# Interleaving the high and low halves of the expert weights and biases into wider matmuls with a two-step combine, and moving the last block's softmax exponentials to the Scalar engine

A Trainium2 kernel in raw Bass, reviewed for correctness before it was run.

## The reference

~~~python
import numpy as np
import jax
import jax.numpy as jnp
def _softmax(x, axis=-1):
    return jax.nn.softmax(x, axis=axis)
def _gelu(x):
    return jax.nn.gelu(x, approximate=True)
def _silu(x):
    return jax.nn.silu(x)
def _sigmoid(x):
    return jax.nn.sigmoid(x)
def _layernorm(x, axis=-1, eps=1e-05):
    m = jnp.mean(x, axis=axis, keepdims=True)
    v = jnp.var(x, axis=axis, keepdims=True)
    return (x - m) / jnp.sqrt(v + eps)
def _scatter_add(tgt, idx, src, axis=0):
    return tgt.at[idx].add(src)
def _segment_sum(src, seg, n):
    return jax.ops.segment_sum(src, seg, n)
kernel_name = 'mk_adj_ffn_d1_adj_r2_488191'
def setup_inputs(seed: int=0):
    np.random.seed(seed)
    _w = jnp.asarray
    def _rec_inputs():
        import jax
        import jax.numpy as jnp
        _gk = jax.random.key(seed)
        x = -0.0005207 + 1.001 * jax.random.normal(jax.random.fold_in(_gk, 1), (8192, 128), jnp.float32)
        _a = jax.random.bernoulli(jax.random.fold_in(_gk, 2), 0.000488281, (8192, 8192))
        _a = jnp.logical_or(_a, jnp.eye(8192, dtype=bool))
        _af = _a.astype(jnp.float32)
        _af = _af / jnp.maximum(_af.sum(-1, keepdims=True), 1.0)
        adj = _af
        return (x, adj)
    x, adj = _rec_inputs()
    def _L0_gnn_setup():
        import jax, jax.numpy as jnp
        import numpy as np
        N = 4096
        IN_DIM = 128
        OUT_DIM = 128
        key = jax.random.key(seed)
        k1, k2, k3 = jax.random.split(key, 3)
        features = jax.random.normal(k1, (N, IN_DIM), dtype=jnp.float32)
        A = jax.random.uniform(k2, (N, N), dtype=jnp.float32)
        A = A / jnp.sum(A, axis=-1, keepdims=True)
        weight = jax.random.normal(k3, (IN_DIM * 2, OUT_DIM), dtype=jnp.float32) * np.sqrt(6.0 / (IN_DIM * 2 + OUT_DIM))
        bias = jnp.zeros((OUT_DIM,), dtype=jnp.float32)
        return {'features': features, 'A': A, 'weight': weight, 'bias': bias}
    _L0_gnn_all = _L0_gnn_setup()
    _L0_gnn_in = {k: v for k, v in _L0_gnn_all.items() if k in ('weight', 'bias')}
    del _L0_gnn_all
    def _L0_ffn_setup():
        import jax, jax.numpy as jnp
        import numpy as np
        C = 128
        HID = 512
        E = 8
        TEMP = 1.0
        key = jax.random.key(seed)
        ks = jax.random.split(key, 7)
        x = jax.random.normal(ks[0], (8, 8192, C), dtype=jnp.float32)
        W1 = jax.random.normal(ks[1], (C, HID), dtype=jnp.float32) * 0.02
        b1 = jnp.zeros((HID,), dtype=jnp.float32)
        Wg = jax.random.normal(ks[2], (HID, E), dtype=jnp.float32) * 0.02
        bg = jnp.zeros((E,), dtype=jnp.float32)
        Wd = jax.random.normal(ks[3], (E, HID, C), dtype=jnp.float32) * 0.02
        bd = jnp.zeros((E, C), dtype=jnp.float32)
        return {'x': x, 'W1': W1, 'b1': b1, 'Wg': Wg, 'bg': bg, 'Wd': Wd, 'bd': bd}
    _L0_ffn_all = _L0_ffn_setup()
    _L0_ffn_in = {k: v for k, v in _L0_ffn_all.items() if k in ('W1', 'b1', 'Wg', 'bg', 'Wd', 'bd')}
    del _L0_ffn_all
    return {'x': x, 'adj': adj, 'L0_gnn_weight': _L0_gnn_in['weight'], 'L0_gnn_bias': _L0_gnn_in['bias'], 'L0_ffn_W1': _L0_ffn_in['W1'], 'L0_ffn_b1': _L0_ffn_in['b1'], 'L0_ffn_Wg': _L0_ffn_in['Wg'], 'L0_ffn_bg': _L0_ffn_in['bg'], 'L0_ffn_Wd': _L0_ffn_in['Wd'], 'L0_ffn_bd': _L0_ffn_in['bd']}
def reference(x, adj, L0_gnn_weight, L0_gnn_bias, L0_ffn_W1, L0_ffn_b1, L0_ffn_Wg, L0_ffn_bg, L0_ffn_Wd, L0_ffn_bd):
    import jax
    import jax.numpy as jnp
    def _L0_gnn_ref(features, A, weight, bias):
        import jax, jax.numpy as jnp
        import numpy as np
        N = 4096
        IN_DIM = 128
        OUT_DIM = 128
        agg_feats = jnp.matmul(A, features)
        cat_feats = jnp.concatenate([features, agg_feats], axis=-1)
        out = jnp.einsum('nd,df->nf', cat_feats, weight)
        return jax.nn.relu(out + bias)
    def _L0_ffn_ref(x, W1, b1, Wg, bg, Wd, bd):
        import jax, jax.numpy as jnp
        import numpy as np
        C = 128
        HID = 512
        E = 8
        TEMP = 1.0
        orig_shape = x.shape
        xf = x.reshape(-1, orig_shape[-1])
        H = jax.nn.gelu(xf @ W1 + b1, approximate=False)
        probs = jax.nn.softmax((H @ Wg + bg) / TEMP, axis=-1)
        assign = jnp.argmax(probs, axis=-1)
        out = jnp.zeros_like(xf)
        for e in range(Wd.shape[0]):
            y = H @ Wd[e] + bd[e]
            sel = (assign == e)[:, None]
            out = out + jnp.where(sel, probs[:, e:e + 1] * y, 0.0)
        return out.reshape(orig_shape)
    x = x + _L0_gnn_ref(_layernorm(x, axis=-1), adj, L0_gnn_weight, L0_gnn_bias)
    x = x + _L0_ffn_ref(_layernorm(x, axis=-1)[None], L0_ffn_W1, L0_ffn_b1, L0_ffn_Wg, L0_ffn_bg, L0_ffn_Wd, L0_ffn_bd)[0]
    return x
_drawn_inputs = setup_inputs
def setup_inputs(seed=0):
    import zlib
    import numpy as np
    out = dict(_drawn_inputs(seed))
    spreads = {'L0_gnn_bias': (0.0, 0.1),
     'L0_ffn_b1': (0.0, 0.8),
     'L0_ffn_bg': (0.0, 0.628),
     'L0_ffn_bd': (0.0, 0.8)}
    factors = {'L0_ffn_W1': 7.651, 'L0_ffn_Wg': 7.237, 'L0_ffn_Wd': 8.0}
    for name, (base, spread) in spreads.items():
        noise = np.random.default_rng([zlib.crc32(name.encode()), seed]).standard_normal(out[name].shape)
        drawn = base * np.exp(spread * noise) if base else spread * noise
        out[name] = jnp.asarray(drawn.astype(out[name].dtype))
    for name, factor in factors.items():
        out[name] = (out[name] * factor).astype(out[name].dtype)
    return out
~~~

## The kernel before

This version passed the check below.

Parts that the change does not touch are left out, as marked.

~~~python
from contextlib import ExitStack
import concourse.bass as bass
from concourse import mybir
F32 = mybir.dt.float32
F32R = mybir.dt.float32r
BF16 = mybir.dt.bfloat16
I32 = mybir.dt.int32
U32 = mybir.dt.uint32
ALU = mybir.AluOpType
ACT = mybir.ActivationFunctionType
AX_X = mybir.AxisListType.X
P = 128
N = 8192
D = 128
HID = 512
E = 8
BT = 4
BN = BT * P
NB = N // BN
KH = HID // P
G = 4
NC = N // P // G
RAW = 4
HC = 2
GH = G // HC
NH = NC * HC
HL = 4
XS = 4
REGION = N + P
ROW = D + 4
DUMMY = E * REGION
MAXT = N // P + E
assert MAXT % 12 == 0
PAIRS = MAXT // 2
EPS = 1e-5
RING = 6
C_ID, C_TRI, C_ONE = 0, P, 2 * P
C_IOTA = 3 * P
C_BASE = C_IOTA + E
C_HALF = C_BASE + E + 1
C_E = C_HALF + BT
C_P = C_E + BT * E
C_J = C_P + 1
C_ROW0 = C_J + MAXT
C_LEN = C_ROW0 + P
def kernel_body(nc, x, adj, w12, gnn_b, w1, b1, wg, bg, wd, bd, consts, tokens, out):
    with ExitStack() as ctx:
        def sb(name, shape, dt=F32, stack=ctx):
            return stack.enter_context(nc.sbuf_tensor(name, shape, dt))
        def sem(name):
            return ctx.enter_context(nc.semaphore(name))
        buckets = nc.dram_tensor("buckets", [DUMMY + P, ROW], F32, kind="Internal").ap()
        ps = ctx.enter_context(nc.psum_tensor("ps", [P, 8, 512], F32))
        AGG, TB, HB, GB, ZB = 0, 2, 3, 5, (6, 3)
# ... lines 55 to 104 left out
        one.close()
        two = ctx
        wdraw = sb("wdraw", [P, KH * E * D], F32, two)
        rows2 = sb("rows2", [P, RING, 2, ROW], F32, two)
        tail0 = sb("tail0", [P, 2, 2 * D], F32, two)
        nt = sb("nt", [P, E], F32, two)
        cnt = sb("cnt", [P, E], I32, two)
        cnt2 = sb("cnt2", [P, E], I32, two)
        end = sb("end", [P, E], F32, two)
        past = sb("past", [P, MAXT, E], F32, two)
        pastn = sb("pastn", [P, MAXT, E], F32, two)
        ej = sb("ej", [P, MAXT], F32, two)
        sj = sb("sj", [P, MAXT], F32, two)
        used = sb("used", [P, MAXT], F32, two)
        rj = sb("rj", [P, MAXT], F32, two)
        tab = sb("tab", [P, 2, MAXT], I32, two)
        fill = sb("fill", [P, (RAW * G * BN - KH * E * D - RING * 2 * ROW - 4 * D - 4 * E
                               - 2 * MAXT * E - 6 * MAXT)], F32, two)
        wdh = sb("wdh", [P, KH, E * D], F32R, two)
        wdl = sb("wdl", [P, KH, E * D], F32R, two)
        bdb = sb("bdb", [P, E * D], F32, two)
        xh2 = sb("xh2", [P, 2, 2 * P], F32R, two)
        xl2 = sb("xl2", [P, 2, 2 * P], F32R, two)
        hid2 = sb("hid2", [P, KH, 2 * P], F32, two)
        hh = sb("hh", [P, 2, KH, 2 * P], F32R, two)
        hl = sb("hl", [P, 2, KH, 2 * P], F32R, two)
        ids = sb("ids", [P, 2, 2], U32, two)
        bdh = sb("bdh", [P, E * D], F32R, two)
        bdl = sb("bdl", [P, E * D], F32R, two)
        pick0 = sb("pick0", [P, P], F32R, two)
        o2 = sb("o2", [P, 2, 2, D], F32, two)
        raw_in = [sem(f"raw_in{s}") for s in range(RAW)]
        xg_in = [sem(f"xg_in{s}") for s in range(XS)]
        cst_in, w12_in, gb_in, w1_in, w_in = sem("cst_in"), sem("w12_in"), sem("gb_in"), sem("w1_in"), sem("w_in")
        cast_done, w1h_done, w1l_done, pad_done = sem("cast_done"), sem("w1h_done"), sem("w1l_done"), sem("pad_done")
        hi_done, lo_done, part_done = sem("hi_done"), sem("lo_done"), sem("part_done")
        bn_done, parts_done, var_done = sem("bn_done"), sem("parts_done"), sem("var_done")
        ve_done, rs_done = sem("ve_done"), sem("rs_done")
        nm_done, xn_done, xnt_done = sem("nm_done"), sem("xn_done"), sem("xnt_done")
        turned_done, zu_done, zh_done, zl_done = sem("turned_done"), sem("zu_done"), sem("zh_done"), sem("zl_done")
        agt_done, ag_turned, pre_done, x2_done = sem("agt_done"), sem("ag_turned"), sem("pre_done"), sem("x2_done")
        xh_done, xl_done, h_done, gelu_done = sem("xh_done"), sem("xl_done"), sem("h_done"), sem("gelu_done")
        gate_done, lg_done, mx_done, df_done = sem("gate_done"), sem("lg_done"), sem("mx_done"), sem("df_done")
        ex_done, less_done, cand_done, first_done = sem("ex_done"), sem("less_done"), sem("cand_done"), sem("first_done")
        oh_done, sum_done, prob_done, count_done = sem("oh_done"), sem("sum_done"), sem("prob_done"), sem("count_done")
        at_done, pick_done, slotf_done, slot_done = sem("at_done"), sem("pick_done"), sem("slotf_done"), sem("slot_done")
        run_done, scattered = sem("run_done"), sem("scattered")
        padslot_done, padded, step_done, tab_done = sem("padslot_done"), sem("padded"), sem("step_done"), sem("tab_done")
        wd_in, bd_in, wdh_done, wdl_done = sem("wd_in"), sem("bd_in"), sem("wdh_done"), sem("wdl_done")
        rows_in = [sem(f"rows_in{s}") for s in range(RING)]
        n2_done, t2_done, xh2_done, xl2_done = sem("n2_done"), sem("t2_done"), sem("xh2_done"), sem("xl2_done")
        h2_done, gelu2_done, hh_done, hl_done = sem("h2_done"), sem("gelu2_done"), sem("hh_done"), sem("hl_done")
        y_done, out_done = sem("y_done"), sem("out_done")
        bdh_done, bdl_done, pick_in = sem("bdh_done"), sem("bdl_done"), sem("pick_in")
        o_done = [sem(f"o_done{s}") for s in range(RING)]
        stored = [sem("stored0"), sem("stored1")]
        def ln_index(q):
            return q + NC
        def pad_regions(eng, experts):
            for e in experts:
                r = eng.value_load(padslot[0:1, e:e + 1], min_val=0, max_val=DUMMY)
                eng.dma_start(buckets[bass.ds(r, P), :], padrows[:]).then_inc(padded, 16)
        block = ctx.enter_context(nc.Block())
        @block.sync
        def _(sp):
            def load_x(slot_, g, nth):
                sp.dma_start(xg[:, slot_, :], x[bass.ds(g * P, P), :]).then_inc(xg_in[slot_], 16)
            def load_chunk(b, c):
                if not (isinstance(b, int) and b == 0 and c < RAW):
                    sp.wait_ge(lo_done, b * NH + (c - RAW + 1) * HC)
                sp.dma_start(raw[:, c % RAW, :, :].rearrange("p h n -> p (h n)"), adj[bass.ds((b * NC + c) * P, P), :]).then_inc(raw_in[c % RAW], 16)
            load_x(0, 0, 0)
            sp.dma_start(cst[:], consts).then_inc(cst_in, 16)
# ... lines 178 to 206 left out
            sp.wait_ge(lo_done, NB * NH)
            sp.dma_start(wdraw[:], wd).then_inc(wd_in, 16)
            sp.wait_ge(part_done, NB * NH)
            sp.dma_start(bdb[:], bd.partition_broadcast(P)).then_inc(bd_in, 16)
            def load_rows(k, nth, i):
                for t in range(2):
                    r = sp.value_load(tab[0:1, 0, bass.ds(i * 2 + t, 1)], min_val=0, max_val=DUMMY)
                    sp.dma_start(rows2[:, k, t, :], buckets[bass.ds(r, P), :]).then_inc(rows_in[k], 16)
            sp.wait_ge(pad_done, 1)
            sp.wait_ge(padslot_done, 1)
# ... lines 217 to 227 left out
        def _(act):
            def split_hi(b, c):
                act.wait_ge(raw_in[c % RAW], (b * (NC // RAW) + c // RAW + 1) * 16)
                for h in range(HC):
                    j = c * HC + h
                    if not (isinstance(b, int) and b == 0 and j < HL):
                        act.wait_ge(part_done, b * NH + (j - HL + 1))
                    act.copy(hi[:, j % HL, :], raw[:, c % RAW, h, :]).then_inc(hi_done, 1)
            def start_apply(g):
                act.wait_ge(nm_done, g + 1)
                if g >= 2:
                    act.wait_ge(xnt_done, g - 1)
                for t in range(BT):
                    last = act.activation(xn[:, g % 2, t, :], xg[:, g % XS, t * D:(t + 1) * D], ACT.Identity,
                                          bias=nm[:, g % 2, t:t + 1], scale=rs[:, g % 2, t:t + 1])
                last.then_inc(xn_done, 1)
            def turned_copy(g):
                act.wait_ge(xnt_done, g + 1)
                if g >= 1:
                    act.wait_ge(zu_done, g)
                act.copy(turned[:], ps[:, TB, :]).then_inc(turned_done, 1)
            def z_hi(g):
                act.wait_ge(zu_done, g + 1)
# ... lines 251 to 275 left out
            act.wait_ge(w1_in, 16)
            act.copy(w1h[:], w1raw).then_inc(w1h_done, 1)
            act.wait_ge(w_in, 16 * 4)
            def aggregate_copy(q, s):
                act.wait_ge(part_done, q * NH + NH)
                act.copy(turned[:], ps[:, AGG + s, :]).then_inc(agt_done, 1)
            def ln_hi(q):
                act.wait_ge(xnt_done, ln_index(q) + 1)
                act.copy(xh[:], ps[:, TB, :]).then_inc(xh_done, 1)
            def gelu(q, h):
                act.wait_ge(h_done, q * KH + (h + 1))
                act.activation(hid[:, h, :], ps[:, HB + h % 2, :], ACT.Gelu, bias=b1c[:, h:h + 1]).then_inc(gelu_done, 1)
            def behind(q, s, c):
                if c == 1:
                    aggregate_copy(q, s)
                if c == 9:
                    ln_hi(q)
                if c == 12:
                    gelu(q, 0)
                    gelu(q, 1)
                if c == 14:
                    gelu(q, 2)
                    gelu(q, 3)
            def body(b, s):
                for c in range(NC):
                    behind(b - 1, 1 - s, c)
                    split_hi(b, c)
            body(1, 1)
            with act.Fori(1, NB // 2) as i:
                body(i * 2, 0)
                body(i * 2 + 1, 1)
            for c in range(NC):
                behind(NB - 1, (NB - 1) % 2, c)
            act.wait_ge(padslot_done, 1)
            pad_regions(act, range(E // 2, E))
            act.wait_ge(wd_in, 16)
            act.wait_ge(part_done, NB * NH)
            act.copy(wdh[:].rearrange("p k n -> p (k n)"), wdraw[:]).then_inc(wdh_done, 1)
            act.wait_ge(bd_in, 16)
            act.copy(bdh[:], bdb[:]).then_inc(bdh_done, 1)
            act.copy(pick0[:], cst[:, C_ROW0:C_ROW0 + P]).then_inc(pick_in, 1)
            def ln_hi2(i, s):
                act.wait_ge(t2_done, i + 1)
                act.copy(xh2[:, s, :], ps[:, T2B + s, 0:2 * P]).then_inc(xh2_done, 1)
            def hidden_hi(i, s):
                act.wait_ge(h2_done, i + 1)
                if not (isinstance(i, int) and i == 0):
                    act.wait_ge(hl_done, i)
                for h in range(KH):
                    act.activation(hid2[:, h, :], ps[:, H2B + 2 * s + h // 2, (h % 2) * 2 * P:(h % 2 + 1) * 2 * P],
                                   ACT.Gelu, bias=b1c[:, h:h + 1]).then_inc(gelu2_done, 1)
                act.wait_ge(gelu2_done, i * KH + KH)
                if not (isinstance(i, int) and i < 2):
                    act.wait_ge(y_done, i - 1)
                act.copy(hh[:, s, :, :], hid2[:]).then_inc(hh_done, 1)
            ln_hi2(0, 0)
            ln_hi2(1, 1)
            hidden_hi(0, 0)
# ... lines 334 to 344 left out
        def _(dve):
# ... lines 346 to 349 left out
            def split_lo(b, c):
                for h in range(HC):
                    j = c * HC + h
                    dve.wait_ge(hi_done, b * NH + (j + 1))
                    nc.vector.tensor_tensor(lo[:, j % HL, :], raw[:, c % RAW, h, :], hi[:, j % HL, :].bitcast(F32),
                                            ALU.subtract).then_inc(lo_done, 1)
            def ln_stats(n, tile, v=0):
                for t in range(BT):
                    last = nc.vector.bn_stats(st[:, t, :], tile(t))
                last.then_inc(bn_done, 1)
                dve.wait_ge(bn_done, n + 1)
                nc.vector.tensor_tensor(ms[:, v, :], st[:, :, 1], st[:, :, 4], ALU.add)
                nc.vector.tensor_tensor(md[:], st[:, :, 1], st[:, :, 4], ALU.subtract)
                nc.vector.tensor_tensor(vs[:], st[:, :, 2], st[:, :, 5], ALU.add).then_inc(parts_done, 1)
                dve.wait_ge(parts_done, n + 1)
                nc.vector.scalar_tensor_tensor(out=md[:], in0=md[:], scalar=0.25, in1=md[:],
                                               op0=ALU.mult, op1=ALU.mult)
                nc.vector.tensor_scalar(vs[:], vs[:], 1.0 / D, EPS, ALU.mult, ALU.add).then_inc(var_done, 1)
                dve.wait_ge(var_done, n + 1)
                nc.vector.tensor_tensor(ve[:], md[:], vs[:], ALU.add).then_inc(ve_done, 1)
            def ln_scalars(n, v=0):
                dve.wait_ge(rs_done, n + 1)
                nc.vector.scalar_tensor_tensor(out=nm[:, v, :], in0=ms[:, v, :], scalar=-0.5, in1=rs[:, v, :],
                                               op0=ALU.mult, op1=ALU.mult).then_inc(nm_done, 1)
            def ln_apply(n, tile):
                ln_scalars(n)
                dve.wait_ge(nm_done, n + 1)
                for t in range(BT):
                    last = nc.vector.tensor_scalar(xn[:, 0, t, :], tile(t), rs[:, 0, t:t + 1], nm[:, 0, t:t + 1],
                                                   ALU.mult, ALU.add)
                last.then_inc(xn_done, 1)
            def x_tile(g):
                return lambda t: xg[:, g % XS, t * D:(t + 1) * D]
# ... lines 383 to 385 left out
            def z_lo(g):
# ... lines 387 to 393 left out
                nc.vector.tensor_tensor(zl[:, sl].rearrange("p (t d) -> p t d", t=BT), zu[:, 1::2, :],
                                        zh[:, sl].bitcast(F32).rearrange("p (t d) -> p t d", t=BT),
                                        ALU.subtract).then_inc(zl_done, 1)
            start_stats(0)
            ln_scalars(0, 0)
# ... lines 399 to 414 left out
            dve.wait_ge(w1h_done, 1)
            nc.vector.tensor_tensor(w1l[:], w1raw, w1h[:].bitcast(F32), ALU.subtract).then_inc(w1l_done, 1)
            def residual(q, s):
                dve.wait_ge(ag_turned, q + 1)
                nc.vector.tensor_tensor(pre[:], ps[:, TB, :], u[:, bass.ds(q * BN, BN)], ALU.add).then_inc(pre_done, 1)
                if isinstance(q, int):
                    dve.wait_ge(xg_in[s], 16 * (NC // XS + q // 2 + 1))
# ... lines 422 to 424 left out
                nc.vector.scalar_tensor_tensor(out=rows[:, s, :, 0:D], in0=pre[:].rearrange("p (t d) -> p t d", t=BT),
                                               scalar=0.0, in1=xg[:, s, :].rearrange("p (t d) -> p t d", t=BT),
                                               op0=ALU.max, op1=ALU.add).then_inc(x2_done, 1)
            def x2_tile(s):
                return lambda t: rows[:, s, t, 0:D]
            def ln_lo(q, s):
                dve.wait_ge(xh_done, q + 1)
                nc.vector.tensor_tensor(xl[:], ps[:, TB, :], xh[:].bitcast(F32), ALU.subtract).then_inc(xl_done, 1)
            def row_scalars(q, s):
                nc.vector.tensor_copy(rows[:, s, :, D], rs[:, 0, :])
# ... lines 435 to 447 left out
            def route(r, s, c):
                four = ps[:, GB, 0:BT * E].rearrange("p (t e) -> p t e", t=BT)
                iota = cst[:, C_IOTA:C_IOTA + E].unsqueeze(1).to_broadcast([P, BT, E])
                if c == 0:
                    dve.wait_ge(w_in, 16 * 4)
                    dve.wait_ge(gate_done, r + 1)
                    nc.vector.tensor_tensor(lg[:], four, bgb[:].unsqueeze(1).to_broadcast([P, BT, E]),
                                            ALU.add).then_inc(lg_done, 1)
                if c == 1:
                    dve.wait_ge(lg_done, r + 1)
                    nc.vector.tensor_reduce(mx[:], lg[:], AX_X, ALU.max).then_inc(mx_done, 1)
                    dve.wait_ge(mx_done, r + 1)
                    nc.vector.tensor_tensor(df[:], lg[:], mx[:].unsqueeze(2).to_broadcast([P, BT, E]),
                                            ALU.subtract).then_inc(df_done, 1)
                if c == 2:
                    dve.wait_ge(df_done, r + 1)
                    nc.vector.tensor_scalar(cand[:], df[:], 0.0, float(E), ALU.is_lt, ALU.mult).then_inc(less_done, 1)
                    dve.wait_ge(less_done, r + 1)
                    nc.vector.tensor_tensor(cand[:], cand[:], iota, ALU.add).then_inc(cand_done, 1)
                    dve.wait_ge(cand_done, r + 1)
                    nc.vector.tensor_reduce(first[:], cand[:], AX_X, ALU.min).then_inc(first_done, 1)
                if c == 3:
                    dve.wait_ge(first_done, r + 1)
                    nc.vector.tensor_tensor(oh[:], iota, first[:].unsqueeze(2).to_broadcast([P, BT, E]),
                                            ALU.is_equal).then_inc(oh_done, 1)
                if c == 6:
                    dve.wait_ge(ex_done, r + 1)
                    nc.vector.tensor_reduce(sm[:], ex[:], AX_X, ALU.add).then_inc(sum_done, 1)
                    dve.wait_ge(sum_done, r + 1)
                    nc.vector.reciprocal(rows[:, s, :, D + 2], sm[:]).then_inc(prob_done, 1)
                if c == 8:
                    dve.wait_ge(count_done, r + 1)
                    nc.vector.tensor_tensor(place[:], four, run[:, 0:E].unsqueeze(1).to_broadcast([P, BT, E]),
                                            ALU.add).then_inc(at_done, 1)
                    nc.vector.tensor_copy(rows[:, s, :, D + 3].bitcast(I32), tok[:, bass.ds(r * BT, BT)])
                if c == 9:
                    dve.wait_ge(at_done, r + 1)
                    nc.vector.tensor_tensor(place[:], place[:], oh[:], ALU.mult).then_inc(pick_done, 1)
                    nc.vector.tensor_tensor(run[:, 0:E], run[:, 0:E], ps[:, GB, BT * E:(BT + 1) * E],
                                            ALU.add).then_inc(run_done, 1)
                    dve.wait_ge(pick_done, r + 1)
                    nc.vector.tensor_reduce(slotf[:], place[:], AX_X, ALU.add).then_inc(slotf_done, 1)
                    dve.wait_ge(slotf_done, r + 1)
                    nc.vector.tensor_copy(slot[:, s, :], slotf[:]).then_inc(slot_done, 1)
            def body(b, s, xcount, routed=True):
                for c in range(NC):
                    behind(b - 1, 1 - s, c, xcount)
# ... lines 495 to 509 left out
            steps = [0]
            def then(ins):
                ins.then_inc(step_done, 1)
                steps[0] += 1
                dve.wait_ge(step_done, steps[0])
            dve.wait_ge(lo_done, NB * NH)
            then(nc.vector.tensor_tensor(nt[:], run[:, 0:E], cst[:, C_BASE:C_BASE + E], ALU.subtract))
            then(nc.vector.tensor_scalar(cnt[:], nt[:], float(P - 1), None, ALU.add))
            then(nc.vector.tensor_scalar(cnt2[:], cnt[:], 7, None, ALU.arith_shift_right))
            then(nc.vector.tensor_copy(nt[:], cnt2[:]))
            then(nc.vector.tensor_copy(end[:, 0:1], nt[:, 0:1]))
            for e in range(1, E):
                then(nc.vector.tensor_tensor(end[:, e:e + 1], end[:, e - 1:e], nt[:, e:e + 1], ALU.add))
            js = cst[:, C_J:C_J + MAXT]
            then(nc.vector.tensor_tensor(past[:], js.unsqueeze(2).to_broadcast([P, MAXT, E]),
                                         end[:].unsqueeze(1).to_broadcast([P, MAXT, E]), ALU.is_ge))
            nc.vector.tensor_reduce(ej[:], past[:], AX_X, ALU.add)
            then(nc.vector.tensor_tensor(pastn[:], past[:], nt[:].unsqueeze(1).to_broadcast([P, MAXT, E]), ALU.mult))
            then(nc.vector.tensor_reduce(sj[:], pastn[:], AX_X, ALU.add))
            nc.vector.tensor_scalar(used[:], ej[:], float(E), float(P), ALU.is_lt, ALU.mult)
            then(nc.vector.tensor_tensor(sj[:], js, sj[:], ALU.subtract))
            then(nc.vector.tensor_tensor(sj[:], sj[:], used[:], ALU.mult))
            then(nc.vector.scalar_tensor_tensor(out=rj[:], in0=ej[:], scalar=float(REGION), in1=sj[:],
                                                op0=ALU.mult, op1=ALU.add))
            nc.vector.tensor_copy(tab[:, 0, :], rj[:])
            then(nc.vector.tensor_scalar(ej[:], ej[:], float(E - 1), float(D), ALU.min, ALU.mult))
            nc.vector.tensor_copy(tab[:, 1, :], ej[:]).then_inc(tab_done, 1)
            dve.wait_ge(wdh_done, 1)
            nc.vector.tensor_tensor(wdl[:].rearrange("p k n -> p (k n)"), wdraw[:],
                                    wdh[:].bitcast(F32).rearrange("p k n -> p (k n)"), ALU.subtract).then_inc(wdl_done, 1)
            def normalise2(i, k, rcount):
                dve.wait_ge(rows_in[k], rcount)
                if not (isinstance(i, int) and i < 2):
                    dve.wait_ge(t2_done, i - 1)
                for t in range(2):
                    last = nc.vector.tensor_scalar(tail0[:, k % 2, t * D:(t + 1) * D], rows2[:, k, t, 0:D],
                                                   rows2[:, k, t, D:D + 1], rows2[:, k, t, D + 1:D + 2],
                                                   ALU.mult, ALU.add)
                last.then_inc(n2_done, 1)
            def ln_lo2(i, s):
                dve.wait_ge(xh2_done, i + 1)
                nc.vector.tensor_tensor(xl2[:, s, :], ps[:, T2B + s, 0:2 * P], xh2[:, s, :].bitcast(F32),
                                        ALU.subtract).then_inc(xl2_done, 1)
            def hidden_lo(i, s):
                dve.wait_ge(hh_done, i + 1)
                nc.vector.tensor_tensor(hl[:, s, :, :], hid2[:], hh[:, s, :, :].bitcast(F32),
                                        ALU.subtract).then_inc(hl_done, 1)
            def combine(i, k, ocount):
                s = k % 2
                dve.wait_ge(y_done, i + 1)
                if ocount is not None:
                    dve.wait_ge(stored[s], ocount)
                for t in range(2):
                    last = nc.vector.scalar_tensor_tensor(out=o2[:, s, t, :], in0=ps[:, YB + s, t * D:(t + 1) * D],
                                                          scalar=rows2[:, k, t, D + 2:D + 3],
                                                          in1=rows2[:, k, t, 0:D], op0=ALU.mult, op1=ALU.add)
                last.then_inc(out_done, 1)
                nc.vector.tensor_copy(ids[:, s, :], rows2[:, k, :, D + 3].bitcast(U32)).then_inc(o_done[k], 1)
            dve.wait_ge(bdh_done, 1)
            nc.vector.tensor_tensor(bdl[:], bdb[:], bdh[:].bitcast(F32), ALU.subtract).then_inc(bdl_done, 1)
            normalise2(0, 0, 32)
            normalise2(1, 1, 32)
            ln_lo2(0, 0)
            normalise2(2, 2, 32)
            ln_lo2(1, 1)
            hidden_lo(0, 0)
            def steps2(i, r, k, c_ok=True, n_ok=True, t_ok=True, h_ok=True, ocount=None):
                if t_ok:
                    ln_lo2(i + 2, k % 2)
                if n_ok:
                    normalise2(i + 3, (k + 3) % RING, (r + (k + 3) // RING + 1) * 32)
                if c_ok:
                    combine(i - 1, (k - 1) % RING, ocount)
                if h_ok:
                    hidden_lo(i + 1, (k + 1) % 2)
            def o_count(r, k):
                return r * (32 * RING // 2) + 32 * ((k - 3) // 2 + 1)
            for k in range(RING):
# ... lines 588 to 598 left out
        def _(pool):
            def rstd(n, v=0):
                pool.wait_ge(ve_done, n + 1)
                nc.gpsimd.tensor_tensor(rs[:, v, :], ve[:], cst[:, C_HALF:C_HALF + BT], ALU.pow).then_inc(rs_done, 1)
            def exps(r):
                pool.wait_ge(df_done, r + 1)
                nc.gpsimd.tensor_tensor(ex[:].rearrange("p t e -> p (t e)"), cst[:, C_E:C_E + BT * E],
                                        df[:].rearrange("p t e -> p (t e)"), ALU.pow).then_inc(ex_done, 1)
            def scatter(r, s):
                pool.wait_ge(cst_in, 16)
                pool.wait_ge(slot_done, r + 1)
                pool.wait_ge(prob_done, r + 1)
                for t in range(BT):
                    nc.gpsimd.indirect_dma_start(
                        out=buckets, out_offset=bass.IndirectOffsetOnAxis(ap=slot[:, s, t:t + 1], axis=0),
                        in_=rows[:, s, t, :], in_offset=None).then_inc(scattered, 16)
            nc.gpsimd.memset(padrows[:, 0:D + 3], 0.0)
            nc.gpsimd.memset(padrows[:, D + 3:ROW].bitcast(I32), N).then_inc(pad_done, 1)
            pool.wait_ge(cst_in, 16)
            for g in range(NC):
                if g >= 2:
                    pool.wait_ge(xn_done, g - 1)
                rstd(g, g % 2)
            rstd(ln_index(0))
            with pool.Fori(1, NB // 2) as i:
                for s in range(2):
                    r = i * 2 + (s - 2)
                    exps(r)
                    rstd(ln_index(r + 1))
                    scatter(r, s)
            exps(NB - 2)
            rstd(ln_index(NB - 1))
            scatter(NB - 2, 0)
            exps(NB - 1)
            scatter(NB - 1, 1)
            def store(r, k):
                pool.wait_ge(cst_in, 16)
                pool.wait_ge(o_done[k], r)
                for t in range(2):
                    nc.gpsimd.indirect_dma_start(
                        out=out, out_offset=bass.IndirectOffsetOnAxis(
                            ap=ids[:, k % 2, t:t + 1], axis=0),
                        in_=o2[:, k % 2, t, :], in_offset=None,
                        bounds_check=N - 1, oob_is_err=False).then_inc(stored[k % 2], 16)
            with pool.Fori(1, PAIRS // RING + 1) as i:
                for k in range(RING):
                    store(i, k)
            pool.wait_ge(stored[0], 16 * PAIRS)
            pool.wait_ge(stored[1], 16 * PAIRS)
        @block.tensor
        def _(pe):
            def split_product(dst, ah, al, bh, bl, start, stop):
                nc.tensor.matmul(dst, ah, bh, start=start, stop=False)
                nc.tensor.matmul(dst, ah, bl, start=False, stop=False)
                return nc.tensor.matmul(dst, al, bh, start=False, stop=stop)
            def chunk(b, s, c):
                for j in range(c * HC, (c + 1) * HC):
                    pe.wait_ge(lo_done, b * NH + (j + 1))
                    for g in range(GH):
                        k = j * GH + g
                        zs, ns = slice(k * P, (k + 1) * P), slice(g * BN, (g + 1) * BN)
                        last = split_product(ps[:, AGG + s, :], zh[:, zs], zl[:, zs], hi[:, j % HL, ns],
                                             lo[:, j % HL, ns], start=(k == 0), stop=(k == G * NC - 1))
                    last.then_inc(part_done, 1)
            def turn_norm(n, v=0):
                pe.wait_ge(xn_done, n + 1)
                for t in range(BT):
                    last = nc.tensor.transpose(ps[:, TB, t * P:(t + 1) * P], xn[:, v, t, :], ident)
                last.then_inc(xnt_done, 1)
            def z_and_u(g):
                pe.wait_ge(turned_done, g + 1)
                if g >= 2:
                    pe.wait_ge(zl_done, g - 1)
                for t in range(BT):
                    last = nc.tensor.matmul(ps[:, ZB[g % 2] + t // 2, (t % 2) * 2 * D:(t % 2 + 1) * 2 * D],
                                            turned[:, t * P:(t + 1) * P], w12s[:], start=True, stop=True)
                last.then_inc(zu_done, 1)
            pe.wait_ge(cst_in, 16)
            turn_norm(0, 0)
# ... lines 678 to 692 left out
            def behind(q, s, c):
                if c == 2:
                    pe.wait_ge(agt_done, q + 1)
                    for t in range(BT):
                        last = nc.tensor.transpose(ps[:, TB, t * P:(t + 1) * P], turned[:, t * P:(t + 1) * P], ident)
                    last.then_inc(ag_turned, 1)
                if c == 7:
                    turn_norm(ln_index(q))
                if c in (10, 12):
                    for h in range(c - 10, c - 8):
                        pe.wait_ge(xl_done, q + 1)
                        if c == 12:
                            pe.wait_ge(gelu_done, q * KH + (h - 1))
                        hs = slice(h * P, (h + 1) * P)
                        split_product(ps[:, HB + h % 2, :], w1h[:, hs], w1l[:, hs], xh[:], xl[:],
                                      start=True, stop=True).then_inc(h_done, 1)
                if c == 14:
                    pe.wait_ge(w_in, 16 * 4)
                    pe.wait_ge(gelu_done, q * KH + KH)
                    for t in range(BT):
                        for h in range(KH):
                            last = nc.tensor.matmul(ps[:, GB, t * E:(t + 1) * E], hid[:, h, t * P:(t + 1) * P],
                                                    wgs[:, h, :], start=(h == 0), stop=(h == KH - 1))
                    last.then_inc(gate_done, 1)
            def count(r, c):
                if c == 5:
# ... lines 719 to 724 left out
                    for t in range(BT):
                        last = nc.tensor.matmul(ps[:, GB, BT * E:(BT + 1) * E], ones[:], oh[:, t, :],
                                                start=False, stop=(t == BT - 1), skip_group_check=True)
                    last.then_inc(count_done, 1)
            def body(b, s, counted=True):
                for c in range(NC):
                    behind(b - 1, 1 - s, c)
# ... lines 732 to 744 left out
            def turn2(i, s):
                pe.wait_ge(n2_done, i + 1)
                for t in range(2):
                    last = nc.tensor.transpose(ps[:, T2B + s, t * P:(t + 1) * P], tail0[:, s, t * D:(t + 1) * D], ident)
                last.then_inc(t2_done, 1)
            def hidden2(i, s):
                pe.wait_ge(xl2_done, i + 1)
                if not (isinstance(i, int) and i < 2):
                    pe.wait_ge(gelu2_done, i * KH - KH)
                for h in range(KH):
                    hs = slice(h * P, (h + 1) * P)
                    last = split_product(ps[:, H2B + 2 * s + h // 2, (h % 2) * 2 * P:(h % 2 + 1) * 2 * P],
                                         w1h[:, hs], w1l[:, hs], xh2[:, s, :], xl2[:, s, :], start=True, stop=True)
                last.then_inc(h2_done, 1)
            def expert(i, s, es):
                pe.wait_ge(hl_done, i + 1)
                if not (isinstance(i, int) and i < 2):
                    pe.wait_ge(out_done, i - 1)
                for t in range(2):
                    e = es[t]
                    dst = ps[:, YB + s, t * D:(t + 1) * D]
                    for k in range(KH):
                        ts = slice(t * P, (t + 1) * P)
                        split_product(dst, hh[:, s, k, ts], hl[:, s, k, ts], wdh[:, k, bass.ds(e, D)],
                                      wdl[:, k, bass.ds(e, D)], start=(k == 0), stop=False)
                    nc.tensor.matmul(dst, pick0[:], bdh[:, bass.ds(e, D)], start=False, stop=False)
                    last = nc.tensor.matmul(dst, pick0[:], bdl[:, bass.ds(e, D)], start=False, stop=True)
                last.then_inc(y_done, 1)
            pe.wait_ge(gelu_done, NB * KH)
            pe.wait_ge(run_done, NB)
            turn2(0, 0)
            turn2(1, 1)
            hidden2(0, 0)
            pe.wait_ge(xl2_done, 1)
            turn2(2, 0)
            hidden2(1, 1)
            def experts_of(i, n=2):
                _, es = nc.values_load_multi_w_load_instructions(
                    tab[0:1, 1, bass.ds(i * 2, 2 * n)], engines=[mybir.EngineType.PE], min_val=0, max_val=(E - 1) * D,
                    skip_runtime_bounds_check_because="the table holds min(e, E - 1) * D, e a sum of comparisons")
                return es
            def steps2(i, s, es, t_ok=True, h_ok=True):
                expert(i, s, es)
                if h_ok:
                    hidden2(i + 2, s)
                if t_ok:
                    pe.wait_ge(xl2_done, i + 2)
                    turn2(i + 3, 1 - s)
            pe.wait_ge(wdl_done, 1)
            pe.wait_ge(bdl_done, 1)
            pe.wait_ge(tab_done, 1)
            es = experts_of(0)
            steps2(0, 0, es[0:2])
            steps2(1, 1, es[2:4])
            with pe.Fori(1, PAIRS // 2 - 2) as i:
                es = experts_of(i * 2)
                steps2(i * 2, 0, es[0:2])
                steps2(i * 2 + 1, 1, es[2:4])
# ... lines 803 to 821 left out
def kernel(**inputs):
# ... lines 823 to 843 left out
    args = [nc.dram_tensor(f"in_{k}", v.shape, mybir.dt.from_np(v.dtype), kind="ExternalInput").ap()
# ... lines 845 to 847 left out
    out = nc.dram_tensor("out", (N, D), F32, kind="ExternalOutput").ap()
# ... lines 849 to 852 left out
~~~

## The change

The expert stage stores the high and low float32r parts of each expert's weights side by side in `wd2`, and those of the bias in `bd2`. One 256-column matmul then multiplies the high hidden part by both parts, and a 128-column matmul adds the low hidden part times the high weights. The two column halves in PSUM are added during the combine through `half2`, with the gate probability and the residual folded in. The exponentials of the last routing block move from the Pool `pow` to a ScalarE `Exp`, which shortens the tail before the expert stage.

~~~diff
--- before.py
+++ after.py
@@ -119,19 +119,18 @@
         rj = sb("rj", [P, MAXT], F32, two)
         tab = sb("tab", [P, 2, MAXT], I32, two)
         fill = sb("fill", [P, (RAW * G * BN - KH * E * D - RING * 2 * ROW - 4 * D - 4 * E
                                - 2 * MAXT * E - 6 * MAXT)], F32, two)
-        wdh = sb("wdh", [P, KH, E * D], F32R, two)
-        wdl = sb("wdl", [P, KH, E * D], F32R, two)
+        wd2 = sb("wd2", [P, KH * E, 2, D], F32R, two)
         bdb = sb("bdb", [P, E * D], F32, two)
         xh2 = sb("xh2", [P, 2, 2 * P], F32R, two)
         xl2 = sb("xl2", [P, 2, 2 * P], F32R, two)
         hid2 = sb("hid2", [P, KH, 2 * P], F32, two)
         hh = sb("hh", [P, 2, KH, 2 * P], F32R, two)
         hl = sb("hl", [P, 2, KH, 2 * P], F32R, two)
         ids = sb("ids", [P, 2, 2], U32, two)
-        bdh = sb("bdh", [P, E * D], F32R, two)
-        bdl = sb("bdl", [P, E * D], F32R, two)
+        bd2 = sb("bd2", [P, E, 2, D], F32R, two)
+        half2 = sb("half2", [P, 2, 2, D], F32, two)
         pick0 = sb("pick0", [P, P], F32R, two)
         o2 = sb("o2", [P, 2, 2, D], F32, two)
         raw_in = [sem(f"raw_in{s}") for s in range(RAW)]
         xg_in = [sem(f"xg_in{s}") for s in range(XS)]
@@ -153,9 +152,9 @@
         wd_in, bd_in, wdh_done, wdl_done = sem("wd_in"), sem("bd_in"), sem("wdh_done"), sem("wdl_done")
         rows_in = [sem(f"rows_in{s}") for s in range(RING)]
         n2_done, t2_done, xh2_done, xl2_done = sem("n2_done"), sem("t2_done"), sem("xh2_done"), sem("xl2_done")
         h2_done, gelu2_done, hh_done, hl_done = sem("h2_done"), sem("gelu2_done"), sem("hh_done"), sem("hl_done")
-        y_done, out_done = sem("y_done"), sem("out_done")
+        y_done, half_done, out_done = sem("y_done"), sem("half_done"), sem("out_done")
         bdh_done, bdl_done, pick_in = sem("bdh_done"), sem("bdl_done"), sem("pick_in")
         o_done = [sem(f"o_done{s}") for s in range(RING)]
         stored = [sem("stored0"), sem("stored1")]
         def ln_index(q):
@@ -305,15 +304,17 @@
                 body(i * 2, 0)
                 body(i * 2 + 1, 1)
             for c in range(NC):
                 behind(NB - 1, (NB - 1) % 2, c)
+            act.wait_ge(df_done, NB)
+            act.activation(ex[:], df[:], ACT.Exp).then_inc(ex_done, 1)
             act.wait_ge(padslot_done, 1)
             pad_regions(act, range(E // 2, E))
             act.wait_ge(wd_in, 16)
             act.wait_ge(part_done, NB * NH)
-            act.copy(wdh[:].rearrange("p k n -> p (k n)"), wdraw[:]).then_inc(wdh_done, 1)
+            act.copy(wd2[:, :, 0, :], wdraw[:].rearrange("p (k d) -> p k d", d=D)).then_inc(wdh_done, 1)
             act.wait_ge(bd_in, 16)
-            act.copy(bdh[:], bdb[:]).then_inc(bdh_done, 1)
+            act.copy(bd2[:, :, 0, :], bdb[:].rearrange("p (e d) -> p e d", d=D)).then_inc(bdh_done, 1)
             act.copy(pick0[:], cst[:, C_ROW0:C_ROW0 + P]).then_inc(pick_in, 1)
             def ln_hi2(i, s):
                 act.wait_ge(t2_done, i + 1)
                 act.copy(xh2[:, s, :], ps[:, T2B + s, 0:2 * P]).then_inc(xh2_done, 1)
@@ -531,13 +532,13 @@
             then(nc.vector.tensor_tensor(sj[:], sj[:], used[:], ALU.mult))
             then(nc.vector.scalar_tensor_tensor(out=rj[:], in0=ej[:], scalar=float(REGION), in1=sj[:],
                                                 op0=ALU.mult, op1=ALU.add))
             nc.vector.tensor_copy(tab[:, 0, :], rj[:])
-            then(nc.vector.tensor_scalar(ej[:], ej[:], float(E - 1), float(D), ALU.min, ALU.mult))
+            then(nc.vector.tensor_scalar(ej[:], ej[:], float(E - 1), float(2 * D), ALU.min, ALU.mult))
             nc.vector.tensor_copy(tab[:, 1, :], ej[:]).then_inc(tab_done, 1)
             dve.wait_ge(wdh_done, 1)
-            nc.vector.tensor_tensor(wdl[:].rearrange("p k n -> p (k n)"), wdraw[:],
-                                    wdh[:].bitcast(F32).rearrange("p k n -> p (k n)"), ALU.subtract).then_inc(wdl_done, 1)
+            nc.vector.tensor_tensor(wd2[:, :, 1, :], wdraw[:].rearrange("p (k d) -> p k d", d=D),
+                                    wd2[:, :, 0, :].bitcast(F32), ALU.subtract).then_inc(wdl_done, 1)
             def normalise2(i, k, rcount):
                 dve.wait_ge(rows_in[k], rcount)
                 if not (isinstance(i, int) and i < 2):
                     dve.wait_ge(t2_done, i - 1)
@@ -559,15 +560,23 @@
                 dve.wait_ge(y_done, i + 1)
                 if ocount is not None:
                     dve.wait_ge(stored[s], ocount)
                 for t in range(2):
-                    last = nc.vector.scalar_tensor_tensor(out=o2[:, s, t, :], in0=ps[:, YB + s, t * D:(t + 1) * D],
+                    last = nc.vector.scalar_tensor_tensor(out=half2[:, s, t, :], in0=ps[:, YB + s, t * 2 * D:t * 2 * D + D],
                                                           scalar=rows2[:, k, t, D + 2:D + 3],
                                                           in1=rows2[:, k, t, 0:D], op0=ALU.mult, op1=ALU.add)
+                last.then_inc(half_done, 1)
+                dve.wait_ge(half_done, i + 1)
+                for t in range(2):
+                    last = nc.vector.scalar_tensor_tensor(out=o2[:, s, t, :],
+                                                          in0=ps[:, YB + s, t * 2 * D + D:(t + 1) * 2 * D],
+                                                          scalar=rows2[:, k, t, D + 2:D + 3],
+                                                          in1=half2[:, s, t, :], op0=ALU.mult, op1=ALU.add)
                 last.then_inc(out_done, 1)
                 nc.vector.tensor_copy(ids[:, s, :], rows2[:, k, :, D + 3].bitcast(U32)).then_inc(o_done[k], 1)
             dve.wait_ge(bdh_done, 1)
-            nc.vector.tensor_tensor(bdl[:], bdb[:], bdh[:].bitcast(F32), ALU.subtract).then_inc(bdl_done, 1)
+            nc.vector.tensor_tensor(bd2[:, :, 1, :], bdb[:].rearrange("p (e d) -> p e d", d=D),
+                                    bd2[:, :, 0, :].bitcast(F32), ALU.subtract).then_inc(bdl_done, 1)
             normalise2(0, 0, 32)
             normalise2(1, 1, 32)
             ln_lo2(0, 0)
             normalise2(2, 2, 32)
@@ -628,9 +637,8 @@
                     scatter(r, s)
             exps(NB - 2)
             rstd(ln_index(NB - 1))
             scatter(NB - 2, 0)
-            exps(NB - 1)
             scatter(NB - 1, 1)
             def store(r, k):
                 pool.wait_ge(cst_in, 16)
                 pool.wait_ge(o_done[k], r)
@@ -761,15 +769,17 @@
                 if not (isinstance(i, int) and i < 2):
                     pe.wait_ge(out_done, i - 1)
                 for t in range(2):
                     e = es[t]
-                    dst = ps[:, YB + s, t * D:(t + 1) * D]
+                    both = ps[:, YB + s, t * 2 * D:(t + 1) * 2 * D]
+                    upper = ps[:, YB + s, t * 2 * D:t * 2 * D + D]
+                    ts = slice(t * P, (t + 1) * P)
                     for k in range(KH):
-                        ts = slice(t * P, (t + 1) * P)
-                        split_product(dst, hh[:, s, k, ts], hl[:, s, k, ts], wdh[:, k, bass.ds(e, D)],
-                                      wdl[:, k, bass.ds(e, D)], start=(k == 0), stop=False)
-                    nc.tensor.matmul(dst, pick0[:], bdh[:, bass.ds(e, D)], start=False, stop=False)
-                    last = nc.tensor.matmul(dst, pick0[:], bdl[:, bass.ds(e, D)], start=False, stop=True)
+                        wk = wd2[:, k * E:(k + 1) * E, :, :].rearrange("p e h d -> p (e h d)")
+                        nc.tensor.matmul(both, hh[:, s, k, ts], wk[:, bass.ds(e, 2 * D)], start=(k == 0), stop=False)
+                        nc.tensor.matmul(upper, hl[:, s, k, ts], wk[:, bass.ds(e, D)], start=False, stop=False)
+                    last = nc.tensor.matmul(both, pick0[:], bd2[:].rearrange("p e h d -> p (e h d)")[:, bass.ds(e, 2 * D)],
+                                            start=False, stop=True)
                 last.then_inc(y_done, 1)
             pe.wait_ge(gelu_done, NB * KH)
             pe.wait_ge(run_done, NB)
             turn2(0, 0)
@@ -779,10 +789,10 @@
             turn2(2, 0)
             hidden2(1, 1)
             def experts_of(i, n=2):
                 _, es = nc.values_load_multi_w_load_instructions(
-                    tab[0:1, 1, bass.ds(i * 2, 2 * n)], engines=[mybir.EngineType.PE], min_val=0, max_val=(E - 1) * D,
-                    skip_runtime_bounds_check_because="the table holds min(e, E - 1) * D, e a sum of comparisons")
+                    tab[0:1, 1, bass.ds(i * 2, 2 * n)], engines=[mybir.EngineType.PE], min_val=0, max_val=(E - 1) * 2 * D,
+                    skip_runtime_bounds_check_because="the table holds min(e, E - 1) * 2 * D, e a sum of comparisons")
                 return es
             def steps2(i, s, es, t_ok=True, h_ok=True):
                 expert(i, s, es)
                 if h_ok:
~~~

## The check

The check is the build for the chip, then a run in the instruction-level simulator with its race detector on. The run must end, and the outputs must be finite and agree with the reference within bounds. The ways it can end:

A. it passes
B. a data race: two accesses to the same memory (SBUF, PSUM or DRAM) that nothing orders, a PSUM bank conflict among them
C. a semaphore race: a wait that different increments can meet, or an increment or clear that is not ordered with a wait and can change what the wait sees
D. deadlock or hang: instructions wait on each other for ever, whether the build finds the cycle, the simulator stops, or the run times out
E. NaN or inf turns up in an output or on the way
F. wrong values: finite, but they differ from the reference by more than the check allows
G. a read of memory that was never written or still holds another tile's data, or an access out of bounds
H. the build refuses the kernel: no space, an operand or instruction that the hardware rules do not allow, or a check of the builder such as low-precision accumulation
I. the chip stops the program with an error

## The review, before the run

**`ex_done`, now incremented by two engines.** Pool runs `exps` for r = 0..NB-3 in the loop and then `exps(NB - 2)`, which is NB-1 = 15 increments. ACT adds the sixteenth. DVE waits `ex_done, r + 1`, up to 16.

An early ACT increment could satisfy the wait for 15. However, ACT first waits `df_done, NB`. DVE produces that in route(NB-1) at c == 1, after route(NB-2) has passed its own `ex_done` wait at c == 6. The two increments are therefore ordered.

The same chain protects `ex`. Its last reader before ACT's write is the `sm` reduction of NB-2, which DVE waits out on `sum_done`. The single `df` has no later writer.

**Deadlock.** ACT issues `Exp` after the last gelu and before `padslot_done`. The last `df` needs gate logits, which depend on gelus that ACT has already issued. `prob_done`, the pads and the last scatter come after `Exp`, so no cycle appears.

**Overlay of `wd2`.** The phase-two tensors reuse phase-one space. `wd2` holds 32·2·128 = 8192 floats, exactly the old `wdh` plus `wdl`. ACT now writes stripes over the whole range, including the part only DVE wrote before. By size, that range is probably the old `zh` (8192 floats). ACT waits `part_done, NB * NH`, so PE has consumed every `zh`, and DVE's reads of `zh` precede `zl_done`.

`bd2` likewise keeps the 2048 floats of its predecessors. `half2` adds 2 KiB and shifts `pick0` and `o2` by 512 floats. The omitted allocations hide what lies below. ACT's `pick0` write follows both `padslot_done` and `part_done`, and DVE writes `half2` and `o2` much later.

**Producers before PE.** ACT's high copy reaches PE through `wdh_done`, then DVE's subtract, then `wdl_done`. The bias follows the same path through `bdh_done` and `bdl_done`. Both are still waited on before the first expert.

**Layout and bounds.** `wdraw` is flat in (k, e, d), and splitting it by D gives index k·E+e, matching `wd2`. The table now holds min(e, 7)·256, at most 1792. 1792+256 = 2048 is exactly the width of `wk` and of flattened `bd2`. `max_val` was updated, and `rj` is computed before `ej` is rescaled.

**PSUM.** Each `both` is 256 fp32 columns, so two tokens fill the 512-column bank `YB + s` exactly. Phase two needs two T2B banks, four H2B banks and two YB banks, which is eight.

The start at t = 1 clears the written bits of the whole bank, as the Trainium skill's PSUM page describes. The t = 0 group is complete by then, so nothing is lost. Within a token, `upper` is a subset of the columns that `both` has just started, so it accumulates. The last `both` matmul carries `stop=True` for all columns. A builder that required identical ranges across a group would object here.

**Combine.** The result is prob·upper + x, then prob·lower added, which equals the old expression. `half_done` rises once per combine, and the wait `i + 1` mirrors `y_done`. Only the second token's instruction signals, the in-order pattern `bn_done` already uses. `out_done` moved to the second pass, so PE's `out_done, i - 1` guards both halves before bank reuse. `half2[s]` is rewritten two pairs later, after a later `half_done` wait on the same engine.

**Checked and safe.** All F32R operands are still produced by instructions writing F32R. Each DVE instruction in `combine` has at most one PSUM input. One extra semaphore is small beside the 256 on the core, of which some are reserved.

**Numerics.** The products kept are the same, and only the summation order changes. `Exp` touches the probability of the last block and cannot move its argmax. The ULP errors on the Trainium skill's ScalarE page are far below any plausible bound. Every column read has been written.

**Least trusted place.** The subset accumulation into `upper` inside the group opened by `both`, followed by the two-engine `ex_done`.

Chances: A 0.83, B 0.04, C 0.03, D 0.02, E 0.01, F 0.02, G 0.01, H 0.03, I 0.01.

Forecast: A

## The result

The version passed the check.

## An earlier try

An earlier version of this change failed with a data race:

~~~text
RaceCondition: Single-core race (core 0)
WRITE(oh2) without proper synchronization with prior op READ(oh2) which is DVE instruction #1329, but this WRITE is only synchronized with DVE instructions through #1328.
Prior Instruction I-3108 : DVE TensorScalarPtr wait:S[half_done]>=1 out=[dt.float32@o2_set:[[512, 128], [1, 128]]] in=[dt.float32@ps_set+3200:[[4096, 128], [1, 128]], dt.float32@rows2_set+130:[[1584, 128], [1, 1]], dt.float32@oh2_set:[[256, 128], [1, 128]]] op0=AluOpType.mult reverse0=False op1=AluOpType.add reverse1=False apply_transpose=False is_tensor_scalar_addr=False is_scalar_tensor_tensor=True is_tensor_tensor_scan=False negate_second_output=False 
Current Instruction I-3120 : DVE TensorScalarPtr wait:S[y_done]>=2 out=[dt.float32@oh2_set:[[256, 128], [1, 128]]] in=[dt.float32@ps_set+3584:[[4096, 128], [1, 128]], dt.float32@rows2_set+394:[[1584, 128], [1, 1]], dt.float32@rows2_set+264:[[1584, 128], [1, 128]]] op0=AluOpType.mult reverse0=False op1=AluOpType.add reverse1=False apply_transpose=False is_tensor_scalar_addr=False is_scalar_tensor_tensor=True is_tensor_tensor_scan=False negate_second_output=False 
~~~

From that version to this one:

~~~diff
--- before.py
+++ after.py
@@ -123,19 +123,19 @@
         wd2 = sb("wd2", [P, KH * E, 2, D], F32R, two)
         bdb = sb("bdb", [P, E * D], F32, two)
         xh2 = sb("xh2", [P, 2, 2 * P], F32R, two)
         xl2 = sb("xl2", [P, 2, 2 * P], F32R, two)
         hid2 = sb("hid2", [P, KH, 2 * P], F32, two)
         hh = sb("hh", [P, 2, KH, 2 * P], F32R, two)
         hl = sb("hl", [P, 2, KH, 2 * P], F32R, two)
         ids = sb("ids", [P, 2, 2], U32, two)
         bd2 = sb("bd2", [P, E, 2, D], F32R, two)
-        oh2 = sb("oh2", [P, 2, D], F32, two)
+        half2 = sb("half2", [P, 2, 2, D], F32, two)
         pick0 = sb("pick0", [P, P], F32R, two)
         o2 = sb("o2", [P, 2, 2, D], F32, two)
         raw_in = [sem(f"raw_in{s}") for s in range(RAW)]
         xg_in = [sem(f"xg_in{s}") for s in range(XS)]
         cst_in, w12_in, gb_in, w1_in, w_in = sem("cst_in"), sem("w12_in"), sem("gb_in"), sem("w1_in"), sem("w_in")
         cast_done, w1h_done, w1l_done, pad_done = sem("cast_done"), sem("w1h_done"), sem("w1l_done"), sem("pad_done")
         hi_done, lo_done, part_done = sem("hi_done"), sem("lo_done"), sem("part_done")
         bn_done, parts_done, var_done = sem("bn_done"), sem("parts_done"), sem("var_done")
         ve_done, rs_done = sem("ve_done"), sem("rs_done")
@@ -555,28 +555,28 @@
                 dve.wait_ge(hh_done, i + 1)
                 nc.vector.tensor_tensor(hl[:, s, :, :], hid2[:], hh[:, s, :, :].bitcast(F32),
                                         ALU.subtract).then_inc(hl_done, 1)
             def combine(i, k, ocount):
                 s = k % 2
                 dve.wait_ge(y_done, i + 1)
                 if ocount is not None:
                     dve.wait_ge(stored[s], ocount)
                 for t in range(2):
-                    last = nc.vector.scalar_tensor_tensor(out=oh2[:, t, :], in0=ps[:, YB + s, t * 2 * D:t * 2 * D + D],
+                    last = nc.vector.scalar_tensor_tensor(out=half2[:, s, t, :], in0=ps[:, YB + s, t * 2 * D:t * 2 * D + D],
                                                           scalar=rows2[:, k, t, D + 2:D + 3],
                                                           in1=rows2[:, k, t, 0:D], op0=ALU.mult, op1=ALU.add)
                 last.then_inc(half_done, 1)
                 dve.wait_ge(half_done, i + 1)
                 for t in range(2):
                     last = nc.vector.scalar_tensor_tensor(out=o2[:, s, t, :],
                                                           in0=ps[:, YB + s, t * 2 * D + D:(t + 1) * 2 * D],
                                                           scalar=rows2[:, k, t, D + 2:D + 3],
-                                                          in1=oh2[:, t, :], op0=ALU.mult, op1=ALU.add)
+                                                          in1=half2[:, s, t, :], op0=ALU.mult, op1=ALU.add)
                 last.then_inc(out_done, 1)
                 nc.vector.tensor_copy(ids[:, s, :], rows2[:, k, :, D + 3].bitcast(U32)).then_inc(o_done[k], 1)
             dve.wait_ge(bdh_done, 1)
             nc.vector.tensor_tensor(bd2[:, :, 1, :], bdb[:].rearrange("p (e d) -> p e d", d=D),
                                     bd2[:, :, 0, :].bitcast(F32), ALU.subtract).then_inc(bdl_done, 1)
             normalise2(0, 0, 32)
             normalise2(1, 1, 32)
             ln_lo2(0, 0)
             normalise2(2, 2, 32)
~~~

## Why

The earlier try decides the riskiest place, which is the new staging buffer of `combine`. That try differed only in the buffer: `oh2` had shape `[P, 2, D]` and no index `s`, so every pair wrote the same two rows.

The message names the accesses. The prior read waits `half_done` >= 1 and takes `ps_set+3200`, which is 6·512 + 128: the lower half of token 0 in bank 6, in `combine(0)`. The later write waits `y_done` >= 2 and reads `ps_set+3584`, which is 7·512: token 0 of `combine(1)`.

In DVE program order the read comes first, but nothing waited for it. The last wait on DVE's own progress was `half_done` >= 1. That is signalled by the first pass, before the read, and fits "only synchronized with DVE instructions through #1328" against a read numbered #1329.

`y_done` does not cover it either. `expert(1)` skips its `out_done` wait because `i < 2`. From pair 2 on, that wait is `pe.wait_ge(out_done, i - 1)`, which lags by two pairs.

With `half2[:, s, t, :]` the reuse distance is two pairs, and two chains cover it:

- `combine(2)` rewrites slot 0 after `combine(1)` has waited `half_done` >= 2. That signal comes from a DVE instruction later than the reads of `combine(0)`.
- `combine(2)` waits `y_done` >= 3. `expert(2)` signals that after `out_done` >= 1, which the last read of `combine(0)` raises.

The same lag protects the PSUM banks. `out_done` sits on the second pass, so PE reopens bank `YB + s` only after both halves have been read. Left on the first pass, `out_done` itself would not have covered the reads of the lower half (not run).

Inside one `combine`, the second pass reads `half2` after `dve.wait_ge(half_done, i + 1)`. Without that line the read-after-write would have no semaphore (not run). The Trainium skill's VectorE page says program order alone does not make such a read safe.

In PSUM, only `both` at k == 0 has `start`. It clears the bits of the whole bank, and the group of token 0 is complete when token 1 starts. `upper` adds into columns that `both` has just written. On the chip, a `start` on the first `upper` would clear those bits, so the upper half would lose its first product and the next `both` would overwrite the lower half (not run). The earlier try had the same PE code and reached the simulator, so the builder accepts the narrower accumulation.

The indices moved together. `ej` is scaled by `float(2 * D)`, so the table tops out at 7·256 = 1792, and 1792 + 256 = 2048 is the width of the flattened slice. Had the scale stayed at `D`, odd experts would start in the low half of another expert's block (not run).

`ex_done` now has two writers. Pool supplies 1 + 2·7 = 15 increments over the printed loop and the call `exps(NB - 2)`, and ACT supplies the sixteenth. ACT first waits `df_done, NB`. DVE reaches that signal only after route 14 has waited `ex_done` >= 15, if routes run in order. The last gelu, which ACT issues before `Exp`, also depends on Pool's `rstd(ln_index(NB - 1))`, which follows `exps(NB - 2)` in Pool's order. With `df_done, NB - 1` instead, ACT could have read `df` before the last block's values were in it (not run).

The evidence does not settle how close the outputs lie to the bounds, nor the overlay of phase-two buffers on phase-one space and the route calls, whose lines are left out. There the pass is the only evidence.

## On a chip

The simulator pass leaves open how ScalarE's table-based `Exp` compares on silicon with Pool's `pow` for the last block's probabilities; the ScalarE page measures `exp` as off by up to 165 ULP on inputs in [1, 2), while `df` is at most 0; that is small in itself but not measured in this kernel. The page also says that a switch to another table set costs about 2.7 µs, so whether moving one `Exp` between Gelu calls saves time is not shown.

## The review in hindsight

The forecast was right. The step that decided it was "`half2[s]` is rewritten two pairs later, after a later `half_done` wait on the same engine." That is exactly the property that the earlier try lacked: with one slot the rewrite came one pair later, with no such wait in between.

One flaw is the weighting. The review named as least trusted the "subset accumulation into `upper`" and the two-engine `ex_done`, and gave the slot one sentence. The shown failure lay in the slot. The review did count the distance, but did not say how little room it leaves: `half_done` is raised before the reads of `half2`, so it releases them only one combine later, and `pe.wait_ge(out_done, i - 1)` lags by two pairs. The review also left out the second chain through `out_done` and `y_done`.

The concern that a builder might refuse the narrower accumulation was fair to raise. The earlier try, which reached the simulator with the same PE code, closes it.

## What to carry to other kernels

When a step is split in two with a scratch buffer between the passes, count the reuse distance of the scratch and find a wait that covers its last read, even when reader and next writer are on the same engine. A semaphore raised by the first pass orders the read after the write, but that increment says nothing of the next write after that read. If the existing completion semaphore lags by two trips, it does not cover a single slot; count again with two slots, as the PSUM banks and output buffers beside it already have, and check which wait covers the last read of each.
